# Ordering and semaphore counts of the Pool-side three-way split of the value heads

A Trainium2 kernel in raw Bass, reviewed for correctness before it was run.

## The reference

~~~python
import numpy as np
import jax
import jax.numpy as jnp
def _softmax(x, axis=-1):
    return jax.nn.softmax(x, axis=axis)
def _gelu(x):
    return jax.nn.gelu(x, approximate=True)
def _silu(x):
    return jax.nn.silu(x)
def _sigmoid(x):
    return jax.nn.sigmoid(x)
def _layernorm(x, axis=-1, eps=1e-05):
    m = jnp.mean(x, axis=axis, keepdims=True)
    v = jnp.var(x, axis=axis, keepdims=True)
    return (x - m) / jnp.sqrt(v + eps)
def _scatter_add(tgt, idx, src, axis=0):
    return tgt.at[idx].add(src)
def _segment_sum(src, seg, n):
    return jax.ops.segment_sum(src, seg, n)
kernel_name = 'mk_gnn_resnorm_d1_gnn_r8_9e3543'
def setup_inputs(seed: int=0):
    np.random.seed(seed)
    _w = jnp.asarray
    def _rec_inputs():
        import jax
        import jax.numpy as jnp
        _gk = jax.random.key(seed)
        x = -0.0005963 + 1.001 * jax.random.normal(jax.random.fold_in(_gk, 1), (384, 1024), jnp.float32)
        src = jax.random.randint(jax.random.fold_in(_gk, 2), (6144,), 0, 384, jnp.int32)
        dst = jax.random.randint(jax.random.fold_in(_gk, 3), (6144,), 0, 384, jnp.int32)
        _o = jnp.argsort(dst, stable=True)
        src = src[_o]
        dst = dst[_o]
        edge_type_5 = jax.random.randint(jax.random.fold_in(_gk, 12), (6144,), 0, 5, jnp.int32)
        return (x, src, dst, edge_type_5)
    x, src, dst, edge_type_5 = _rec_inputs()
    def _L0_gnn_setup():
        import jax, jax.numpy as jnp
        import numpy as np
        N = 384
        E = 12288
        IN_F = 1024
        OUT_F = 1024
        H = 16
        D = OUT_F // H
        NUM_ETYPES = 4
        def _build_mask(edge_index, edge_type, edge_type_weights, dtype):
            src, dst = (edge_index[0], edge_index[1])
            w = jax.nn.softplus(edge_type_weights)
            mask = jnp.full((N, N), -jnp.inf, dtype=dtype)
            mask = mask.at[src, dst].set(w[edge_type - 1])
            diag = jnp.diagonal(mask)
            idx = jnp.arange(N)
            mask = mask.at[idx, idx].set(jnp.where(jnp.isneginf(diag), w[3], diag))
            return mask
        key = jax.random.key(seed)
        ks = jax.random.split(key, 20)
        p = lambda k, shape: jax.random.normal(k, shape, dtype=jnp.float32) * 0.02
        return {'x': jax.random.normal(ks[0], (N, IN_F), dtype=jnp.float32), 'edge_index': jax.random.randint(ks[1], (2, E), 0, N), 'edge_type': jax.random.randint(ks[2], (E,), 1, NUM_ETYPES + 1), 'edge_type_weights': jnp.ones((NUM_ETYPES,), jnp.float32) + 0.1 * jax.random.normal(ks[3], (NUM_ETYPES,), dtype=jnp.float32), 'wq': p(ks[4], (OUT_F, IN_F)), 'bq': p(ks[5], (OUT_F,)), 'wk': p(ks[6], (OUT_F, IN_F)), 'bk': p(ks[7], (OUT_F,)), 'wv': p(ks[8], (OUT_F, IN_F)), 'bv': p(ks[9], (OUT_F,)), 'wiq': p(ks[10], (OUT_F, OUT_F)), 'biq': p(ks[11], (OUT_F,)), 'wik': p(ks[12], (OUT_F, OUT_F)), 'bik': p(ks[13], (OUT_F,)), 'wiv': p(ks[14], (OUT_F, OUT_F)), 'biv': p(ks[15], (OUT_F,)), 'wo': p(ks[16], (OUT_F, OUT_F)), 'bo': p(ks[17], (OUT_F,))}
    _L0_gnn_all = _L0_gnn_setup()
    _L0_gnn_in = {k: v for k, v in _L0_gnn_all.items() if k in ('edge_type_weights', 'wq', 'bq', 'wk', 'bk', 'wv', 'bv', 'wiq', 'biq', 'wik', 'bik', 'wiv', 'biv', 'wo', 'bo')}
    del _L0_gnn_all
    return {'x': x, 'src': src, 'dst': dst, 'edge_type_5': edge_type_5, 'L0_gnn_edge_type_weights': _L0_gnn_in['edge_type_weights'], 'L0_gnn_wq': _L0_gnn_in['wq'], 'L0_gnn_bq': _L0_gnn_in['bq'], 'L0_gnn_wk': _L0_gnn_in['wk'], 'L0_gnn_bk': _L0_gnn_in['bk'], 'L0_gnn_wv': _L0_gnn_in['wv'], 'L0_gnn_bv': _L0_gnn_in['bv'], 'L0_gnn_wiq': _L0_gnn_in['wiq'], 'L0_gnn_biq': _L0_gnn_in['biq'], 'L0_gnn_wik': _L0_gnn_in['wik'], 'L0_gnn_bik': _L0_gnn_in['bik'], 'L0_gnn_wiv': _L0_gnn_in['wiv'], 'L0_gnn_biv': _L0_gnn_in['biv'], 'L0_gnn_wo': _L0_gnn_in['wo'], 'L0_gnn_bo': _L0_gnn_in['bo']}
def reference(x, src, dst, edge_type_5, L0_gnn_edge_type_weights, L0_gnn_wq, L0_gnn_bq, L0_gnn_wk, L0_gnn_bk, L0_gnn_wv, L0_gnn_bv, L0_gnn_wiq, L0_gnn_biq, L0_gnn_wik, L0_gnn_bik, L0_gnn_wiv, L0_gnn_biv, L0_gnn_wo, L0_gnn_bo):
    import jax
    import jax.numpy as jnp
    def _L0_gnn_ref(x, edge_index, edge_type, edge_type_weights, wq, bq, wk, bk, wv, bv, wiq, biq, wik, bik, wiv, biv, wo, bo):
        import jax, jax.numpy as jnp
        import numpy as np
        N = 384
        E = 12288
        IN_F = 1024
        OUT_F = 1024
        H = 16
        D = OUT_F // H
        NUM_ETYPES = 4
        def _build_mask(edge_index, edge_type, edge_type_weights, dtype):
            src, dst = (edge_index[0], edge_index[1])
            w = jax.nn.softplus(edge_type_weights)
            mask = jnp.full((N, N), -jnp.inf, dtype=dtype)
            mask = mask.at[src, dst].set(w[edge_type - 1])
            diag = jnp.diagonal(mask)
            idx = jnp.arange(N)
            mask = mask.at[idx, idx].set(jnp.where(jnp.isneginf(diag), w[3], diag))
            return mask
        q = x @ wq.T + bq
        k = x @ wk.T + bk
        v = x @ wv.T + bv
        q2 = (q @ wiq.T + biq).reshape(N, H, D).transpose(1, 0, 2)
        k2 = (k @ wik.T + bik).reshape(N, H, D).transpose(1, 0, 2)
        v2 = (v @ wiv.T + biv).reshape(N, H, D).transpose(1, 0, 2)
        mask = _build_mask(edge_index, edge_type, edge_type_weights, x.dtype)
        scale = 1.0 / np.sqrt(D).astype(np.float32)
        scores = jnp.einsum('hnd,hmd->hnm', q2, k2) * scale + mask[None]
        attn = jax.nn.softmax(scores, axis=-1)
        out = jnp.einsum('hnm,hmd->hnd', attn, v2)
        out = out.transpose(1, 0, 2).reshape(N, OUT_F)
        return out @ wo.T + bo
    edge_index = jnp.stack([src, dst])
    x = _layernorm(x + _L0_gnn_ref(x, edge_index, edge_type_5, L0_gnn_edge_type_weights, L0_gnn_wq, L0_gnn_bq, L0_gnn_wk, L0_gnn_bk, L0_gnn_wv, L0_gnn_bv, L0_gnn_wiq, L0_gnn_biq, L0_gnn_wik, L0_gnn_bik, L0_gnn_wiv, L0_gnn_biv, L0_gnn_wo, L0_gnn_bo), axis=-1)
    return x
_drawn_inputs = setup_inputs
def setup_inputs(seed=0):
    import zlib
    import numpy as np
    out = dict(_drawn_inputs(seed))
    spreads = {}
    factors = {'L0_gnn_edge_type_weights': 28.539,
     'L0_gnn_wq': 5.221,
     'L0_gnn_bq': 8.0,
     'L0_gnn_wk': 5.217,
     'L0_gnn_bk': 64.0,
     'L0_gnn_bv': 7.157,
     'L0_gnn_wiq': 5.218,
     'L0_gnn_biq': 8.0,
     'L0_gnn_wik': 5.209,
     'L0_gnn_bik': 64.0,
     'L0_gnn_biv': 4.508,
     'L0_gnn_bo': 2.875}
    for name, (base, spread) in spreads.items():
        noise = np.random.default_rng([zlib.crc32(name.encode()), seed]).standard_normal(out[name].shape)
        drawn = base * np.exp(spread * noise) if base else spread * noise
        out[name] = jnp.asarray(drawn.astype(out[name].dtype))
    for name, factor in factors.items():
        out[name] = (out[name] * factor).astype(out[name].dtype)
    return out
~~~

## The kernel before

This version failed with a data race:

~~~text
RaceCondition: Single-core race (core 0)
WRITE(v_rest) without proper synchronization with prior op READ(v_rest) which is Pool instruction #70, but this WRITE is only synchronized with Pool instructions through #69.
Prior Instruction I-542 :  PL TensorTensor wait:S[v_step]>=2 out=[dt.bfloat16@vp_set+128:[[2304, 128], [192, 6], [1, 64]]] in=[dt.float32@v_rest_set:[[384, 128], [1, 384]], dt.bfloat16@vp_set+64:[[2304, 128], [192, 6], [1, 64]]] op=AluOpType.subtract  update:S[vp_done]++1
Current Instruction I-561 :  PL TensorTensor out=[dt.float32@v_rest_set:[[384, 128], [1, 128]]] in=[dt.float32@shared_set:R[Pool_tmp_568][[5376, 128], [1, 128]], dt.bfloat16@vp_set+1152:[[2304, 128], [192, 2], [1, 64]]] op=AluOpType.subtract 
~~~

Parts that the change does not touch are left out, as marked.

~~~python
from contextlib import ExitStack
import concourse.bass as bass
import numpy as np
from concourse import mybir
F32 = mybir.dt.float32
F32R = mybir.dt.float32r
BF16 = mybir.dt.bfloat16
FP16 = mybir.dt.float16
I32 = mybir.dt.int32
ACT = mybir.ActivationFunctionType
ALU = mybir.AluOpType
AX_X = mybir.AxisListType.X
ds = bass.ds
P = 128
N = 384
NT = N // P
F = 1024
KT = F // P
HEADS = 16
D = F // HEADS
PAIRS = HEADS // 2
HALF = 512
ETYPES = 4
LN_EPS = 1e-5
E = 6144
CHUNKS = E // P
GC = 8
GROUPS = CHUNKS // GC
GE = GC * P
WC = 4
WINDOWS = CHUNKS // WC
BEYOND = float(1 << 18)
RING = 4
L1_TILES = 3 * KT
IV_TILE = L1_TILES
PAIR_TILE = IV_TILE + KT
WO_TILE = PAIR_TILE + 2 * PAIRS
TILES = WO_TILE + KT
LAST_TILES = TILES - RING
SCORE_PLACE = 3
VALUES_FROM = 5
LEAD = 2
POOL_TILE = PAIR_TILE + LEAD
FIRST_TILES = 2
WARM_UP = 9
START = N + FIRST_TILES * P
HALVES = (slice(0, HALF), slice(HALF, F))
V2_PIECES = [[(2 * n + h, HALVES[h]) for h in range(2)] for n in range(NT)]
OUT_PIECES = [[(6, HALVES[0]), (7, HALVES[1])], [(0, HALVES[0]), (1, HALVES[1])],
              [(3, HALVES[0]), (5, slice(HALF, F - HALF // 2)), (2, slice(F - HALF // 2, F))]]
NEG = -3.0e38
UP = float(1 << 15)
SCALE = 1.0 / 8.0
def gnn_layer(nc, start, x_rows, weights, bias_cols, bias_rows, edge_weights, edge_cols, edge_rows,
              key_rows, mask_cells, out):
    with ExitStack() as ctx:
        def sb(name, shape, dt):
            return ctx.enter_context(nc.sbuf_tensor(name, shape, dt))
        def sem(name):
            return ctx.enter_context(nc.semaphore(name))
# ... lines 61 to 79 left out
        tables, used = [], 0
        for width in (F, P, 3 * CHUNKS, 2 * P, P, CHUNKS, CHUNKS, CHUNKS, 5 * CHUNKS, CHUNKS):
            tables.append(scratch[:, used:used + width])
            used += width
        row, zeros, ec_flat, er_flat, er_key_flat, key, cell_flat, cell_value, one_value_flat, n_later = tables
        ec = ec_flat.bitcast(I32).rearrange("p (a c) -> p a c", a=3)
        er = er_flat[0:CHUNKS, :].bitcast(I32).rearrange("c (a e) -> c a e", a=2)
        er_key = er_key_flat[0:CHUNKS, :]
        cell = cell_flat.bitcast(I32)
        one_value = one_value_flat.rearrange("p (v c) -> p v c", v=5)
        planes = [scratch[:, NT * N * i:NT * N * (i + 1)].bitcast(FP16) for i in range(3)]
        plane_hi = planes[0].rearrange("p (h b n) -> p h b n", h=2, b=NT)
        turned_hi, turned_lo = (p.rearrange("p (h b m q) -> p h b m q", h=2, b=NT, m=NT) for p in planes[1:])
        bcol = sb("bcol", [P, L1_TILES + 2 * PAIRS], F32)
        neg_max, row_sum, row_inv = (sb(n, [P, 2 * NT], F32) for n in ("neg_max", "row_sum", "row_inv"))
        downs = sb("downs", [P, NT], F32)
        stats = sb("stats", [P, NT, 18], F32)
        mean_var = sb("mean_var", [P, NT, 2], F32)
        std = sb("std", [P, NT], F32)
        rstd, shift = sb("rstd", [P, NT], F32), sb("shift", [P, NT], F32)
        h_hi_flat, h_lo_flat = (h[:, :, :].rearrange("p b n -> p (b n)") for h in (h_hi, h_lo))
        plane_lo = [probs_flat[:, NT * N * h:NT * N * h + NT * N // 2].bitcast(FP16).rearrange("p (b n) -> p b n", b=NT)
                    for h in range(2)]
        def w_part(t, s, cols):
            if isinstance(t, int) and t >= LAST_TILES:
                place = slice((t - LAST_TILES) * F + cols.start, (t - LAST_TILES) * F + cols.stop)
                return h_hi_flat[:, place], h_lo_flat[:, place]
            return w_hi[:, s, cols], w_lo[:, s, cols]
        def start_raw(k):
            return shared[:, START * k:START * (k + 1)]
        def x_raw(k):
            return start_raw(k)[:, 0:N]
        def first_raw(k):
            return start_raw(k)[:, N:START].rearrange("p (t c) -> p t c", t=FIRST_TILES)
        def first_part(w, k):
            return w[:, 0:FIRST_TILES, k * P:(k + 1) * P]
        keyb = probs_flat[:, 0:2 * GE].rearrange("p (s e) -> p s e", s=2)
        bo_row = probs_flat[:, 0:F]
        res_flat = res[:, :, :].rearrange("p a b -> p (a b)")
        later = res_flat[:, 0:WC * P // 2].bitcast(BF16)
        unread = res_flat[:, GE:2 * GE].bitcast(mybir.dt.uint8).rearrange("p (s e) -> p s e", s=8)
        ew, ew_abs, ew_exp, ew_ln, ew_pos, soft = (
            sb(n, [P, ETYPES], F32) for n in ("ew", "ew_abs", "ew_exp", "ew_ln", "ew_pos", "soft"))
        att_half, att_sum = (sb(n, [P, N], F32)[:, :] for n in ("att_half", "att_sum"))
        bank = [ctx.enter_context(nc.psum_tensor(f"bank{i}", [P, HALF], F32)) for i in range(8)]
        acc = bank[6:8]
        layer_acc = bank[4:8]
        score_bank = bank[0:6]
        ROW_TILES = (0, 2, 4, 1, 3, 5)
        out_bank = [bank[i] for i in (2, 4)]
        def v_pair(a):
            return v2[:, :, ds(a * P, P)].rearrange("p n (h d) -> p n h d", h=2)
        def v_part(par, z):
            return vp[:, par, :, :, z * D:(z + 1) * D]
        raw_loaded = [sem(f"raw_loaded{s}") for s in range(RING)]
        start_loaded = [sem(f"start_loaded{k}") for k in range(KT)]
        small_loaded = sem("small_loaded")
        edges_loaded = sem("edges_loaded")
        scratch_stored = sem("scratch_stored")
        table_made, table_filled = sem("table_made"), sem("table_filled")
        values_ready = sem("values_ready")
        cells_ready, cells_stored = sem("cells_ready"), sem("cells_stored")
        mask_loaded = sem("mask_loaded")
        rows_loaded = sem("rows_loaded")
        res_loaded = sem("res_loaded")
        biv_loaded, bo_loaded = sem("biv_loaded"), sem("bo_loaded")
        x_hi_done, x_lo_done = sem("x_hi_done"), sem("x_lo_done")
        w_hi_done, w_lo_dve, w_lo_pool = sem("w_hi_done"), sem("w_lo_dve"), sem("w_lo_pool")
        first_w_loaded = sem("first_w_loaded")
        first_hi, first_lo = sem("first_hi"), sem("first_lo")
        third_half_loaded, third_half_hi, third_half_lo = (
            sem(n) for n in ("third_half_loaded", "third_half_hi", "third_half_lo"))
        tile_done = sem("tile_done")
        acc_hi, pair_hi = sem("acc_hi"), sem("pair_hi")
        acc_free = sem("acc_free")
        consts = sem("consts")
        consts_dve = sem("consts_dve")
        edge_prep = sem("edge_prep")
        softplus_ln = sem("softplus_ln")
        v2_acc, v2_ready = sem("v2_acc"), sem("v2_ready")
        vp_hi_done, vp_done = sem("vp_hi_done"), sem("vp_done")
        scores_seen = sem("scores_seen")
        scores_ready, masked, exp_done = (sem(n) for n in ("scores_ready", "masked", "exp_done"))
        pv_done = sem("pv_done")
        v_step = sem("v_step")
        inv_ready, plane_hi_done, plane_lo_done = (
            sem(n) for n in ("inv_ready", "plane_hi_done", "plane_lo_done"))
        turned_hi_landed, turned_lo_landed = (
            [sem(f"{n}{h}") for h in range(2)] for n in ("turned_hi_landed", "turned_lo_landed"))
        half_done, sum_done = sem("half_done"), sem("sum_done")
        att_hi_done, att_lo_done = sem("att_hi_done"), sem("att_lo_done")
        res_ready = sem("res_ready")
        y_ready, var_ready, std_ready, rstd_ready, out_act, out_dve = (
            sem(n) for n in ("y_ready", "var_ready", "std_ready", "rstd_ready", "out_act", "out_dve"))
        stored = sem("stored")
        dve_step = sem("dve_step")
        act_step = sem("act_step")
        pool_step = sem("pool_step")
        block = ctx.enter_context(nc.Block())
        @block.sync
        def _(sp):
            def ring_tile(s):
                sp.dma_start(w_raw[:, s, :], weights[s, :, :]).then_inc(raw_loaded[s], 16)
            def load_tile(t, s):
                sp.wait_ge(w_hi_done, t - RING + 1)
                if t - RING >= POOL_TILE:
                    sp.wait_ge(w_lo_pool, t - RING + 1 - POOL_TILE)
                else:
                    sp.wait_ge(w_lo_dve, t - RING + 1)
                sp.dma_start(w_raw[:, s, :], weights[ds(t, 1), :, :].rearrange("a p n -> (a p) n"))\
                  .then_inc(raw_loaded[s], 16)
            def load_rows(g, slot):
                sp.dma_start(keyb[:, slot, :], key_rows[ds(g, 1), :].to_broadcast([P, GE]))\
                  .then_inc(rows_loaded, 16)
            def start_block(k):
                sp.dma_start(start_raw(k), start[k, :, :]).then_inc(start_loaded[k], 16)
            def third_tile(h):
                sp.dma_start(w_raw[:, FIRST_TILES, HALVES[h]], weights[FIRST_TILES, :, HALVES[h]])\
                  .then_inc((third_half_loaded, raw_loaded[FIRST_TILES])[h], 16)
            sp.dma_start(start_raw(0)[:, N:START], start[0, :, N:START]).then_inc(first_w_loaded, 16)
            start_block(1)
            start_block(3)
            for k in range(5, KT):
                start_block(k)
            for h in range(2):
                third_tile(h)
            sp.dma_start(er[:, :, :], edge_rows).then_inc(edges_loaded, 16)
            sp.dma_start(ec[:, :, :], edge_cols).then_inc(edges_loaded, 16)
            sp.dma_start(ew[:, :], edge_weights.to_broadcast([P, ETYPES])).then_inc(small_loaded, 16)
            sp.dma_start(bcol[:, :], bias_cols).then_inc(small_loaded, 16)
            ring_tile(3)
            for s in range(FIRST_TILES):
                load_tile(RING + s, s)
            sp.wait_ge(edge_prep, 1)
            sp.dma_start(key_rows.rearrange("g (c e) -> (g c) e", e=P), er_key[:, :]).then_inc(scratch_stored, 16)
            sp.wait_ge(scratch_stored, 16)
            sp.wait_ge(w_lo_dve, FIRST_TILES)
            sp.wait_ge(x_lo_done, KT)
            load_rows(0, 0)
            for s in range(FIRST_TILES, RING):
                load_tile(RING + s, s)
            sp.wait_ge(rows_loaded, 16)
            load_rows(1, 1)
            sp.wait_ge(table_made, 1)
            sp.dma_start(mask_cells.rearrange("(t p n) a -> p t (n a)", t=NT, p=P), mask[:, :, :])\
              .then_inc(table_filled, 16)
            def turn(a, h):
                if a:
                    sp.wait_ge(pv_done, NT * a)
                sp.wait_ge(plane_hi_done, 2 * NT * a + NT * (h + 1))
                sp.dma_start_transpose(turned_hi[:, h, :, :, :].rearrange("p b m q -> p (b m) q"),
                                       plane_hi[:, h, :, :].rearrange("p b n -> p (b n)"))\
                  .then_inc(turned_hi_landed[h], 16)
                sp.wait_ge(plane_lo_done, 2 * NT * a + NT * (h + 1))
                sp.dma_start_transpose(turned_lo[:, h, :, :, :].rearrange("p b m q -> p (b m) q"),
                                       plane_lo[h].rearrange("p b n -> p (b n)"))\
                  .then_inc(turned_lo_landed[h], 16)
            for t in range(2 * RING, TILES):
                load_tile(t, t % RING)
                g, s = divmod(t, RING)
                if s == 1 and g < GROUPS:
                    sp.wait_ge(rows_loaded, 16 * g)
                    sp.wait_ge(cells_ready, g - 1)
                    load_rows(g, g % 2)
                if t == IV_TILE + RING + LEAD:
                    sp.wait_ge(cells_ready, GROUPS)
                    sp.dma_start(res[:, :, :], x_rows).then_inc(res_loaded, 16)
                    sp.dma_start(bo_row, bias_rows[1:2, :].to_broadcast([P, F])).then_inc(bo_loaded, 16)
                if t == RING * GROUPS - 1:
                    sp.dma_start(row[:, :], bias_rows[0:1, :].to_broadcast([P, F])).then_inc(biv_loaded, 16)
                a, odd = divmod(t - PAIR_TILE - 2 * RING - 1, 2)
                if a >= 0 and not odd:
                    for h in range(2):
                        turn(a, h)
            for h in range(2):
                turn(PAIRS - 1, h)
            for n in range(NT):
                for h, half in enumerate(HALVES):
                    if n < NT - 1:
                        sp.wait_ge(out_act, 2 * n + h + 1)
                    else:
                        sp.wait_ge((out_dve, out_act)[h], (1, 2 * n + 1)[h])
                    sp.dma_start(out[n * P:(n + 1) * P, half], res[:, n, half]).then_inc(stored, 16)
            sp.wait_ge(stored, 16 * 2 * NT)
        @block.gpsimd
        def _(pool):
            nc.gpsimd.memset(later[:, :], 1.0).then_inc(pool_step, 1)
            nc.gpsimd.memset(ident[:, :], 0.0).then_inc(pool_step, 1)
            pool.wait_ge(pool_step, 2)
            nc.gpsimd.affine_select(out=later[:, :], in_=later[:, :], compare_op=ALU.is_gt, fill=0.0, base=0,
                                    pattern=[[1, WC * P]], channel_multiplier=-1).then_inc(consts, 1)
            nc.gpsimd.affine_select(out=ident[:, :], in_=ident[:, :], compare_op=ALU.not_equal, fill=1.0, base=0,
                                    pattern=[[1, P]], channel_multiplier=-1).then_inc(consts, 1)
            def low_part(t, s):
                pool.wait_ge(w_hi_done, t + 1)
                cols = slice(0, F)
                hi, lo = w_part(t, s, cols)
                nc.gpsimd.tensor_tensor(lo, w_raw[:, s, cols], hi.bitcast(F32), ALU.subtract)\
                    .then_inc(w_lo_pool, 1)
            def v_low(a, par):
                pool.wait_ge(vp_hi_done, a + 1)
                for n in range(NT):
                    ins = nc.gpsimd.tensor_tensor(v_rest[:, n, :].rearrange("p (h d) -> p h d", h=2),
                                                  v_pair(a)[:, n, :, :], v_part(par, 0)[:, n, :, :], ALU.subtract)
                ins.then_inc(v_step, 1)
                rest = v_rest[:, :, :].rearrange("p n (h d) -> p (n h) d", h=2)
                middle, low = (v_part(par, z).rearrange("p n h d -> p (n h) d") for z in (1, 2))
                pool.wait_ge(v_step, 2 * a + 1)
                nc.gpsimd.tensor_copy(middle, rest).then_inc(v_step, 1)
                pool.wait_ge(v_step, 2 * a + 2)
                nc.gpsimd.tensor_tensor(low, rest, middle, ALU.subtract).then_inc(vp_done, 1)
            def att_low(a):
                pool.wait_ge(att_hi_done, a + 1)
                nc.gpsimd.tensor_tensor(att_lo[:, ds(a, 1), :].rearrange("p a n -> p (a n)"), att_sum,
                                        att_hi[:, ds(a, 1), :].rearrange("p a n -> p (a n)").bitcast(F32),
                                        ALU.subtract).then_inc(att_lo_done, 1)
            pool.wait_ge(table_filled, 16)
            pool.wait_ge(values_ready, 1)
            for w in range(WINDOWS):
                if w % (GC // WC) == 0:
                    pool.wait_ge(cells_ready, w // (GC // WC) + 1)
                if w:
                    pool.wait_ge(cells_stored, 16 * WC * w)
                for c in range(WC * w, WC * (w + 1)):
                    nc.gpsimd.indirect_dma_start(
                        out=mask_cells, out_offset=bass.IndirectOffsetOnAxis(ap=cell[:, c:c + 1], axis=0),
                        in_=cell_value[:, c:c + 1], in_offset=None, bounds_check=N * N - 1, oob_is_err=False)\
                        .then_inc(cells_stored, 16)
            pool.wait_ge(cells_stored, 16 * CHUNKS)
            pool.dma_start(mask[:, :, :], mask_cells.rearrange("(t p n) a -> p t (n a)", t=NT, p=P))\
                .then_inc(mask_loaded, 16)
            def step(j, par):
                t = PAIR_TILE + 2 * j
                s0 = (2 * par + LEAD) % RING
                low_part(t + LEAD, s0)
                if isinstance(j, int) and j == 0:
                    pool.wait_ge(res_loaded, 16)
                    pool.wait_ge(bo_loaded, 16)
                    for n in range(NT):
                        nc.gpsimd.tensor_tensor(res[:, n, :], res[:, n, :], bo_row, ALU.add).then_inc(res_ready, 1)
                low_part(t + LEAD + 1, s0 + 1)
                if not (isinstance(j, int) and j < 1):
                    v_low(j - 1, 1 - par)
                if not (isinstance(j, int) and j < 2):
                    att_low(j - 2)
            step(0, 0)
            step(1, 1)
            with pool.Fori(1, PAIRS // 2) as jj:
                step(2 * jj, 0)
                step(2 * jj + 1, 1)
            low_part(WO_TILE + 2, 2)
            low_part(WO_TILE + 3, 3)
            v_low(PAIRS - 1, 1)
            for i in range(RING):
                if i == 1:
                    att_low(PAIRS - 2)
                low_part(LAST_TILES + i, i)
            att_low(PAIRS - 1)
        @block.scalar
        def _(act):
            act.dma_start(x_raw(0), start[0, :, 0:N]).then_inc(start_loaded[0], 16)
            for k in (2, 4):
                act.dma_start(start_raw(k), start[k, :, :]).then_inc(start_loaded[k], 16)
            act.wait_ge(consts_dve, 1)
            nc.scalar.activation(std[:, 0:1], zeros[:, 0:1], ACT.Copy)
            def high_part(t, s, raws):
                act.wait_ge(raw_loaded[s], 16 * (raws - 1 if s < FIRST_TILES else raws))
                nc.scalar.activation(w_part(t, s, slice(0, F))[0], w_raw[:, s, :], ACT.Copy).then_inc(w_hi_done, 1)
            def split(t, s, raws):
                act.wait_ge(tile_done, t - RING + 1)
                high_part(t, s, raws)
            def start_high(k):
                act.wait_ge(start_loaded[k] if k else first_w_loaded, 16)
                nc.scalar.activation(first_part(w_hi, k), first_raw(k), ACT.Copy)\
                    .then_inc(*((first_hi, 1) if k < KT - 1 else (w_hi_done, FIRST_TILES)))
                act.wait_ge(start_loaded[k], 16)
                nc.scalar.activation(x_hi[:, k, :], x_raw(k), ACT.Copy).then_inc(x_hi_done, 1)
            def third_high(h):
                act.wait_ge((third_half_loaded, raw_loaded[FIRST_TILES])[h], 16)
                nc.scalar.activation(w_hi[:, FIRST_TILES, HALVES[h]], w_raw[:, FIRST_TILES, HALVES[h]], ACT.Copy)\
                    .then_inc((third_half_hi, w_hi_done)[h], 1)
            for k in range(KT):
                start_high(k)
            for h in range(2):
                third_high(h)
            act.wait_ge(small_loaded, 32)
            nc.scalar.activation(ew_abs[:, :], ew[:, :], ACT.Abs).then_inc(act_step, 1)
            act.wait_ge(act_step, 1)
            nc.scalar.activation(ew_exp[:, :], ew_abs[:, :], ACT.Exp, scale=-1.0).then_inc(act_step, 1)
            act.wait_ge(act_step, 2)
            nc.scalar.activation(ew_ln[:, :], ew_exp[:, :], ACT.Ln, bias=1.0).then_inc(softplus_ln, 1)
            def group(g, first=False):
                for s in range(RING):
                    t = RING * g + s
                    if not (first and s == 0):
                        high_part(t + LEAD, (s + LEAD) % RING, g + 1 + (s + LEAD) // RING)
                    act.wait_ge(tile_done, t + 1)
                    nc.scalar.activation(h_hi[:, ds(t, 1), :].rearrange("p a n -> p (a n)"), layer_acc[s][:, 0:N],
                                         ACT.Identity, bias=bcol[:, ds(t, 1)]).then_inc(acc_hi, 1)
            group(0, first=True)
            with act.Fori(1, GROUPS) as g:
                group(g)
            for t in range(IV_TILE, PAIR_TILE):
                split(t + LEAD, (t + LEAD) % RING, (t + LEAD) // RING + 1)
                if t == IV_TILE + RING:
                    nc.scalar.activation(ew_abs[:, 0:1], zeros[:, 0:1], ACT.Exp)
            def evacuate(t, u, slot, which):
                act.wait_ge(tile_done, t + 1)
                nc.scalar.activation((q_hi, k_hi)[which][:, slot, :], acc[which][:, 0:N],
                                     ACT.Identity, bias=bcol[:, ds(u, 1)]).then_inc(pair_hi, 1)
            def att_half_out(a, h):
                act.wait_ge(pv_done, NT * a + NT)
                here, there = slice(h * D, (h + 1) * D), slice((1 - h) * D, (2 - h) * D)
                nc.scalar.activation(att_half[here, :], out_bank[h][there, 0:N], ACT.Copy, scale=1.0 / UP)\
                    .then_inc(half_done, 1)
            def att_high(a):
                act.wait_ge(sum_done, 2 * a + 2)
                nc.scalar.activation(att_hi[:, ds(a, 1), :].rearrange("p a n -> p (a n)"), att_sum,
                                     ACT.Copy).then_inc(att_hi_done, 1)
            def v_high(a, par):
                nc.scalar.activation(v_part(par, 0), v_pair(a), ACT.Copy).then_inc(vp_hi_done, 1)
            def exps(a, places):
                for place in places:
                    act.wait_ge(masked, 2 * NT * a + (place + 1))
                    nc.scalar.activation(probs[:, place, :], probs[:, place, :], ACT.Exp,
                                         bias=neg_max[:, place:place + 1], scale=-1.0,
                                         accum_out=row_sum[:, place:place + 1]).then_inc(exp_done, 1)
            def high_planes(a, places):
                for place in places:
                    h, b = divmod(place, NT)
                    if b == 0:
                        if not (isinstance(a, int) and a == 0):
                            act.wait_ge(turned_hi_landed[h], 16 * a)
                        act.wait_ge(inv_ready, 2 * a + (h + 1))
                    nc.scalar.activation(plane_hi[:, h, b, :], probs[:, place, :], ACT.Copy,
                                         scale=row_inv[:, place:place + 1]).then_inc(plane_hi_done, 1)
            def softmax(a):
                exps(a, range(0, 4))
                high_planes(a, (0,))
                exps(a, (4,))
                high_planes(a, (1,))
                exps(a, (5,))
                high_planes(a, range(2, 6))
            def step(j, par, first=0):
                t = PAIR_TILE + 2 * j
                a = j - 1
                s0 = (2 * par + LEAD) % RING
                raws = (t + LEAD) // RING + 1 if isinstance(j, int) else first
                attend = not (isinstance(j, int) and j < 1)
                more = not (isinstance(j, int) and j < 2)
                split(t + LEAD, s0, raws)
                if attend:
                    if isinstance(j, int) and a == 0:
                        act.wait_ge(v2_ready, 2 * NT)
                    v_high(a, 1 - par)
                split(t + LEAD + 1, s0 + 1, raws)
                if attend:
                    softmax(a)
                evacuate(t, L1_TILES + 2 * j, par, 0)
                if more:
                    for h in range(2):
                        att_half_out(j - 2, h)
                    att_high(j - 2)
                evacuate(t + 1, L1_TILES + 1 + 2 * j, par, 1)
            step(0, 0)
            step(1, 1)
            with act.Fori(1, PAIRS // 2) as jj:
                step(2 * jj, 0, first=jj + (PAIR_TILE + LEAD) // RING + 1)
                step(2 * jj + 1, 1, first=jj + (PAIR_TILE + 2 + LEAD) // RING + 1)
            a = PAIRS - 1
            split(WO_TILE + 2, 2, (WO_TILE + 2) // RING + 1)
            v_high(a, 1)
            split(WO_TILE + 3, 3, (WO_TILE + 3) // RING + 1)
            softmax(a)
            for h in range(2):
                att_half_out(a - 1, h)
            act.wait_ge(tile_done, WO_TILE)
            for i in range(RING):
                if i == 1:
                    att_high(a - 1)
                high_part(LAST_TILES + i, i, LAST_TILES // RING + 1)
            for h in range(2):
                att_half_out(a, h)
            att_high(a)
            for n in range(NT):
                act.wait_ge(var_ready, n + 1)
                nc.scalar.activation(std[:, n:n + 1], mean_var[:, n, 1:2], ACT.Sqrt, bias=LN_EPS)\
                    .then_inc(std_ready, 1)
                act.wait_ge(rstd_ready, n + 1)
                for half in HALVES if n < NT - 1 else HALVES[1:]:
                    nc.scalar.activation(res[:, n, half], res[:, n, half], ACT.Identity, bias=shift[:, n:n + 1],
                                         scale=rstd[:, n:n + 1]).then_inc(out_act, 1)
        @block.vector
        def _(dve):
            steps = [0, 0]
            def then_settle(ins):
                steps[1] += 1
                ins.then_inc(dve_step, 1)
                dve.wait_ge(dve_step, steps[0] + steps[1])
            def new_part(before):
                steps[0], steps[1] = before, 0
            nc.vector.memset(zeros[:, :], 0.0).then_inc(consts_dve, 1)
            nc.vector.memset(mask[:, :, :], NEG).then_inc(acc_free, 2)
            nc.vector.memset(downs[:, :], 1.0 / UP)
            nc.vector.memset(att_half, 0.0).then_inc(att_lo_done, 1)
            def low_part(t, s):
                dve.wait_ge(w_hi_done, t + 1)
                cols = slice(0, F)
                hi, lo = w_part(t, s, cols)
                nc.vector.tensor_tensor(lo, w_raw[:, s, cols], hi.bitcast(F32), ALU.subtract)\
# ... lines 490 to 580 left out
            STEPS_PER_GROUP = GC
# ... lines 582 to 613 left out
            def mask_scores(a, place):
                i = ROW_TILES[place]
                if place % NT == 0 and not (isinstance(a, int) and a == 0):
                    dve.wait_ge(turned_lo_landed[place // NT], 16 * a)
                dve.wait_ge(scores_ready, 2 * NT * a + (i + 1))
                dve.sem_inc(scores_seen, 1)
                nc.vector.tensor_tensor_reduce(out=probs[:, place, :], in0=score_bank[i][:, 0:N],
                                               in1=mask[:, i // 2, :], scale=-SCALE, scalar=3.0e38, op0=ALU.add,
                                               op1=ALU.min, accum_out=neg_max[:, place:place + 1]).then_inc(masked, 1)
            def invert(a, h):
# ... lines 624 to 626 left out
                then_settle(nc.vector.reciprocal(row_inv[:, cols], row_inv[:, cols]))
                dve.sem_inc(inv_ready, 1)
            def low_planes(a, places):
                for place in places:
# ... lines 631 to 637 left out
            def attention(a):
                if isinstance(a, int) and a == 0:
                    dve.wait_ge(mask_loaded, 16)
                    dve.wait_ge(res_ready, NT)
# ... lines 642 to 648 left out
            def step(j, par):
                t = PAIR_TILE + 2 * j
                a = j - 1
                more = not (isinstance(j, int) and j < 2)
                if isinstance(j, int) and j < 1:
                    evacuate_pair(L1_TILES + 2 * j, par, 0)
                else:
# ... lines 656 to 661 left out
            SOFTMAX_STEPS = 4
# ... lines 663 to 693 left out
        def _(pe):
            def tile_ready(t, pair_tile=False):
                if pair_tile and not (isinstance(t, int) and t < POOL_TILE):
                    pe.wait_ge(w_lo_pool, t + 1 - POOL_TILE)
                else:
# ... lines 699 to 704 left out
            def by_nodes(pieces, t, left_hi, left_lo, start, stop):
                last = []
                for i, (left, which) in enumerate(((left_hi, 0), (left_hi, 1), (left_lo, 0))):
                    for b, cols in pieces:
                        ins = pe.matmul(bank[b][:, 0:cols.stop - cols.start], left,
                                        w_part(t, t % RING, cols)[which],
                                        start=(start and i == 0), stop=(stop and i == 2))
                        if i == 2:
                            last.append(ins)
# ... lines 714 to 717 left out
            for k in range(KT):
                cols = slice(k * P, (k + 1) * P)
                def first_products(w, x):
                    for t in range(FIRST_TILES):
                        ins = pe.matmul(layer_acc[t][:, 0:N], w[:, t, cols], x[:, k, :],
                                        start=(k == 0 and w is w_hi and x is x_hi), stop=(k == KT - 1 and x is x_lo))
                        if k == KT - 1 and x is x_lo:
                            ins.then_inc(tile_done, 1)
                pe.wait_ge(*((first_hi, k + 1) if k < KT - 1 else (w_hi_done, FIRST_TILES)))
# ... lines 727 to 732 left out
            def group(g, slots=range(RING)):
                for s in slots:
                    t = RING * g + s
                    if isinstance(g, int) and t == FIRST_TILES:
                        pe.wait_ge(third_half_lo, 1)
                    else:
                        tile_ready(t)
                    if not isinstance(g, int):
                        pe.wait_ge(acc_free, t - RING + 3)
                    for k in range(KT):
                        if isinstance(g, int) and t == FIRST_TILES and k == KT // 2:
                            tile_ready(t)
                        ins = by_outputs(layer_acc[s][:, 0:N], s, k, x_hi[:, k, :], x_lo[:, k, :])
# ... lines 746 to 765 left out
            def scores(a, par):
                for b in range(NT):
                    q = slice(b * P, (b + 1) * P)
                    for left, right in ((q_hi, k_hi), (q_hi, k_lo), (q_lo, k_hi)):
                        for h in range(2):
                            here = slice(h * D, (h + 1) * D)
                            ins = pe.matmul(score_bank[2 * b + h][:, 0:N], left[here, par, q], right[here, par, :],
                                            start=(left is q_hi and right is k_hi), stop=(left is q_lo))
                            if left is q_lo:
                                ins.then_inc(scores_ready, 1)
            def values(a, par, m):
                if m == 0:
                    pe.wait_ge(vp_done, a + 1)
                    if isinstance(a, int) and a == PAIRS - 1:
                        pe.wait_ge(sum_done, 2 * a)
                    else:
# ... lines 782 to 796 left out
            def step(j, par):
                start = isinstance(j, int) and j < 1
                more = not (isinstance(j, int) and j < 2)
                a = j - 1
                t = PAIR_TILE + 2 * j
                for which in range(2):
                    tile_ready(t + which, pair_tile=True)
                    pe.wait_ge(acc_free, L1_TILES + 2 * j + (which + 1))
                    for k in range(KT):
# ... lines 806 to 809 left out
                        if start:
                            continue
                        if which == 0 and k == SCORE_PLACE:
                            pe.wait_ge(acc_free, L1_TILES + 2 + 2 * j)
                            if isinstance(a, int) and a == 0:
                                pe.wait_ge(v2_ready, 2 * NT)
                            scores(a, 1 - par)
                        if which == 0 and more and k >= VALUES_FROM:
                            values(j - 2, par, k - VALUES_FROM)
            step(0, 0)
# ... lines 820 to 866 left out
_OUT = (N, F)
def kernel(x, src, dst, edge_type_5, L0_gnn_edge_type_weights, L0_gnn_wq, L0_gnn_bq, L0_gnn_wk, L0_gnn_bk,
# ... lines 869 to 897 left out
    args = [nc.dram_tensor(n, v.shape, mybir.dt.from_np(v.dtype), kind="ExternalInput").ap()
            for n, v in arrays.items()]
    key_rows = nc.dram_tensor("key_rows", (GROUPS, GE), F32, kind="Internal").ap()
    mask_cells = nc.dram_tensor("mask_cells", (N * N, 1), F32, kind="Internal").ap()
    out = nc.dram_tensor("out", _OUT, F32, kind="ExternalOutput").ap()
# ... lines 903 to 906 left out
~~~

## The change

Each pair of value heads is split into three bf16 parts, and the Pool engine, which makes parts 1 and 2, goes through one fp32 buffer, `v_rest`, for every pair. The change makes each later pair wait until the previous pair's last subtraction has finished before `v_rest` is filled again. Inside a pair, `v_step` now advances by three instead of two: once for the subtractions, once from the Pool queue itself after the wait, and once for the copy. The two waits are renumbered to match.

~~~diff
--- before.py
+++ after.py
@@ -276,18 +276,21 @@
                 hi, lo = w_part(t, s, cols)
                 nc.gpsimd.tensor_tensor(lo, w_raw[:, s, cols], hi.bitcast(F32), ALU.subtract)\
                     .then_inc(w_lo_pool, 1)
             def v_low(a, par):
+                if not (isinstance(a, int) and a == 0):
+                    pool.wait_ge(vp_done, a)
                 pool.wait_ge(vp_hi_done, a + 1)
                 for n in range(NT):
                     ins = nc.gpsimd.tensor_tensor(v_rest[:, n, :].rearrange("p (h d) -> p h d", h=2),
                                                   v_pair(a)[:, n, :, :], v_part(par, 0)[:, n, :, :], ALU.subtract)
                 ins.then_inc(v_step, 1)
                 rest = v_rest[:, :, :].rearrange("p n (h d) -> p (n h) d", h=2)
                 middle, low = (v_part(par, z).rearrange("p n h d -> p (n h) d") for z in (1, 2))
-                pool.wait_ge(v_step, 2 * a + 1)
+                pool.wait_ge(v_step, 3 * a + 1)
+                nc.gpsimd.sem_inc(v_step, 1)
                 nc.gpsimd.tensor_copy(middle, rest).then_inc(v_step, 1)
-                pool.wait_ge(v_step, 2 * a + 2)
+                pool.wait_ge(v_step, 3 * a + 3)
                 nc.gpsimd.tensor_tensor(low, rest, middle, ALU.subtract).then_inc(vp_done, 1)
             def att_low(a):
                 pool.wait_ge(att_hi_done, a + 1)
                 nc.gpsimd.tensor_tensor(att_lo[:, ds(a, 1), :].rearrange("p a n -> p (a n)"), att_sum,
~~~

## The check

The check is the build for the chip, then a run in the instruction-level simulator with its race detector on. The run must end, and the outputs must be finite and agree with the reference within bounds. The ways it can end:

A. it passes
B. a data race: two accesses to the same memory (SBUF, PSUM or DRAM) that nothing orders, a PSUM bank conflict among them
C. a semaphore race: a wait that different increments can meet, or an increment or clear that is not ordered with a wait and can change what the wait sees
D. deadlock or hang: instructions wait on each other for ever, whether the build finds the cycle, the simulator stops, or the run times out
E. NaN or inf turns up in an output or on the way
F. wrong values: finite, but they differ from the reference by more than the check allows
G. a read of memory that was never written or still holds another tile's data, or an access out of bounds
H. the build refuses the kernel: no space, an operand or instruction that the hardware rules do not allow, or a check of the builder such as low-precision accumulation
I. the chip stops the program with an error

## The review, before the run

**The reported race on `v_rest`.** The last reader of `v_rest` in pair a-1 is the `low` subtraction, and it carries `.then_inc(vp_done, 1)`. Pair a now begins with `pool.wait_ge(vp_done, a)` when a > 0. Only that subtraction is seen to raise `vp_done`, once per pair, so value a means pairs 0 to a-1 are finished. The copy's read came earlier and is covered by the wait on `v_step`. For pair 1 the wait is for 1, which is exactly the read the detector named as instruction #70. The wait precedes all three subtractions, so n = 0, 1 and 2 are all covered.

Without such a wait the race detector reports this pair, as the printed message shows.

**Counts on `v_step`.**
- Each call adds one from the third subtraction, one from `sem_inc` and one from the copy, so it stands at 3a on entry.
- The wait for 3a+1 needs the subtraction. `sem_inc` comes after that wait on the same queue and cannot satisfy it.
- After it the value is 3a+2. The wait for 3a+3 therefore needs the copy to finish, so `low` reads a complete `middle`.
- For a = 0 the waits are 1 and 3. For a = 1 they are 4 and 6. For a = 7 they are 22 and 24, and 24 is the final total.
- If either increment were missing, the second wait could not be met. No surplus increment lets it pass early.

**`sem_inc` as a queue operation.** The Trainium skill's "PSUM — Partial Sum Buffer" warns that a sequencer-only increment does not signal completion of earlier engine work. Here it follows a wait on the subtraction's own increment and is never used alone as evidence of completion. DVE already uses the same form: `dve.wait_ge(scores_ready, ...)`, then `dve.sem_inc(scores_seen, 1)`, then an engine instruction. No consumer of the extra step is visible, so it looks redundant, but it does no harm.

**Trips.** Pair 0 comes from `step(1, 1)` with an integer a, so the new wait is skipped. The loop with jj = 1 to 3 gives pairs 1 to 6, and the tail calls `v_low(PAIRS - 1, 1)`. Each pair is handled once and in order.

**Deadlock.** `vp_done >= a` depends only on a Pool instruction already issued in an earlier call. It adds no edge to another engine. PE still waits for `vp_done` at a+1, and those increments are unchanged.

**Reuse of `vp`.** Pair a writes the same parity as pair a-2.
- ACT's previous step runs `att_half_out(a - 2, h)`, which waits for `pv_done` at `NT * a + NT` for that earlier pair. Only then does ACT run `v_high(a)` and raise `vp_hi_done`.
- Pool waits for `vp_hi_done` at a+1, so its writes of parts 1 and 2 follow PE's reads.
- Part 0 is protected from Pool's old reads by the chain Pool `vp_done`, PE `values`, `pv_done`, ACT.

**Reads of `v2`.** ACT waits for `v2_ready` at `2 * NT` before pair 0. Pool inherits this through `vp_hi_done`.

**Tail.** Pool's `low_part(LAST_TILES)`, `att_low(PAIRS - 2)` and later tiles match ACT's order of `high_part`, `att_high` and `high_part`. No cycle was found there.

**Shapes, dtypes, numerics.** No operand changes. Both operands of the copy and of `low` are the same views as before, the scratch is fp32 and the parts are bf16. The arithmetic is untouched.

**Build.** Waits computed from loop variables with factors such as `2 * NT * a` already exist on ACT and DVE, so `3 * a + 3` is nothing new in kind.

**Least trusted place.** Execution beyond pair 1 was not reached by the failed run, so later sharing of `att_sum`, `probs` and the planes is unproven. Some of the DVE and PE code for those buffers is not shown. Within the changed block, the extra `sem_inc` on a semaphore also raised by engine instructions deserves a second look, but the counts above settle it.

Chances: A 0.75, B 0.10, C 0.05, D 0.03, E 0.01, F 0.02, G 0.01, H 0.02, I 0.01.

Forecast: A.

## The result

The version failed with a data race.

~~~text
RaceCondition: Single-core race (core 0)
WRITE(scratch) without proper synchronization with prior op WRITE(scratch) that updates turned_hi_landed0 to 128, but this WRITE only waited on turned_hi_landed0 >= 112. Both are SDMA packets (numbered per (queue, engine) ring, over the whole run, in the order their producers registered them): prior is packets on HWDGE queue of SP (qSPDynamicHW) engines 0,1,2,3,4,5,6,7,8,9,10,11,12,13,14,15 (#104 on engine 0); current is packets on HWDGE queue of SP (qSPDynamicHW) engines 0,1,2,3,4,5,6,7,8,9,10,11,12,13,14,15 (#108 on engine 0): the two DMAs spray these bytes over their engines differently (or [cut]
Prior Instruction I-317 :  SP DmaTransposeAnt wait:S[plane_hi_done]>=45 out=[dt.float16@scratch_set+2304:[[6912, 128], [128, 9], [1, 128]]] in=[dt.float16@scratch_set:[[6912, 128], [1, 1152]]] tile_src_rows=16 tile_src_cols=128  update:S[turned_hi_landed0]+=16
Current Instruction I-327 :  SP DmaTransposeAnt wait:S[plane_hi_done]>=45 out=[dt.float16@scratch_set+2304:[[6912, 128], [128, 9], [1, 128]]] in=[dt.float16@scratch_set:[[6912, 128], [1, 1152]]] tile_src_rows=16 tile_src_cols=128  update:S[turned_hi_landed0]+=16
~~~

## The repair

A later version passed the same check. Against the failing version:

~~~diff
--- before.py
+++ after.py
@@ -245,20 +245,18 @@
                     sp.wait_ge(cells_ready, GROUPS)
                     sp.dma_start(res[:, :, :], x_rows).then_inc(res_loaded, 16)
                     sp.dma_start(bo_row, bias_rows[1:2, :].to_broadcast([P, F])).then_inc(bo_loaded, 16)
                 if t == RING * GROUPS - 1:
                     sp.dma_start(row[:, :], bias_rows[0:1, :].to_broadcast([P, F])).then_inc(biv_loaded, 16)
                 a, odd = divmod(t - PAIR_TILE - 2 * RING - 1, 2)
                 if a >= 0 and not odd:
                     for h in range(2):
                         turn(a, h)
-            for h in range(2):
-                turn(PAIRS - 1, h)
             for n in range(NT):
                 for h, half in enumerate(HALVES):
                     if n < NT - 1:
                         sp.wait_ge(out_act, 2 * n + h + 1)
                     else:
                         sp.wait_ge((out_dve, out_act)[h], (1, 2 * n + 1)[h])
                     sp.dma_start(out[n * P:(n + 1) * P, half], res[:, n, half]).then_inc(stored, 16)
             sp.wait_ge(stored, 16 * 2 * NT)
         @block.gpsimd
~~~

## Why

The fault is in the SP queue, in lines the change did not touch. Each pair's planes are meant to be transposed once by `turn(a, h)`, but the last pair is transposed twice.

The constants give `L1_TILES` = 24, `PAIR_TILE` = 32, `WO_TILE` = 48 and `TILES` = 56. The load loop is `for t in range(2 * RING, TILES):`, so t runs from 8 to 55. Inside it, `a, odd = divmod(t - PAIR_TILE - 2 * RING - 1, 2)` is divmod(t - 41, 2). The condition `if a >= 0 and not odd:` holds at t = 41, 43, 45, 47, 49, 51, 53 and 55, which gives a = 0 to 7. The last trip, t = 55, has therefore already issued `turn(7, 0)` and `turn(7, 1)`. After the loop, `for h in range(2):` with `turn(PAIRS - 1, h)` issues both again.

The message carries these numbers. Each high transpose adds 16 to `turned_hi_landed[h]`. The eighth one for h = 0, pair 7 in the loop, brings it to 128, which is the prior write. The current write is the ninth. Both show `plane_hi_done` >= 45, which is `2 * NT * a + NT * (h + 1)` = 42 + 3 for a = 7 and h = 0. Both write the same range, `scratch_set+2304`.

Nothing orders the ninth after the eighth. `turn` waits for `pv_done` at 21 and for `plane_hi_done` and `plane_lo_done`, all of which the first call has already met. It never waits for `turned_hi_landed`. What SP knows of that semaphore comes from other engines. ACT passes `act.wait_ge(turned_hi_landed[h], 16 * a)`, which is 112 for a = 7, before it writes pair 7's planes and raises `plane_hi_done`. This matches "only waited on turned_hi_landed0 >= 112". Between two different pairs that same chain supplies the missing wait. For a repeated pair it is one transpose short.

By the same reasoning the h = 1 transpose and both low transposes are also doubled. The run stopped at the first case, so those are not run.

The repair deletes the two lines after the loop, and that is its whole content. Pairs 0 to 7 are still turned once each by the loop, and the unordered write is gone. This is a cure, because the deleted transposes were surplus work. The version with this repair passed.

The change to `v_low` has nothing to do with this fault. The failing run reports no race on `v_rest`, and the passing version keeps the new `vp_done` wait, the `sem_inc` and the renumbered waits unchanged. The duplicate was already in the earlier version, which stopped at the `v_rest` race first.

The evidence does not settle which chain the detector used to arrive at 112. The PE code that reads the turned planes is left out, and PE's `pv_done` may carry the same knowledge. The end of the message is cut as well, so its remark on how the DMAs spread over the engines is not relied on.

## On a chip

It could do harm on a chip. The repeated transpose appears to write the same bytes, since no shown code changes the plane between the two. However, the Trainium skill's "DMA: Bandwidth & Descriptors" says that when two in-flight DMAs share a semaphore, early completions of the later one can fill a wait meant for the earlier one, so a PE wait for 128 on `turned_hi_landed[0]` could pass while part of pair 7 is still stale. Any such PE wait is in lines left out and no run shows the harm, so this rests on the skill page and the shown semaphore use.

## The review in hindsight

The review forecast A and missed the fault. Its trip count covered only Pool: "Each pair is handled once and in order." For `v_low` that holds. The same count was not made for another per-pair call that has both a loop and a tail, `turn` on SP.

"Tail. Pool's `low_part(LAST_TILES)`, `att_low(PAIRS - 2)` and later tiles match ACT's order" treated the tail as a matter between Pool and ACT and left out SP's.

The review did say that execution beyond pair 1 "was not reached by the failed run" and that the planes were "unproven". It put this under the least trusted place, but gave the missing DVE and PE code as the limit and then turned back to the extra `sem_inc` in the changed block. All the SP code needed was in view. Putting t = 55 into `divmod(t - PAIR_TILE - 2 * RING - 1, 2)` gives a = 7 and odd = 0, and the next lines after the loop call `turn(PAIRS - 1, h)` again. A total of nine increments on `turned_hi_landed[h]` for eight pairs would have shown it before any run.

Its account of `vp_done` and `v_step` was right, and the passing version keeps those lines.

## What to carry to other kernels

When a change cures a race that stopped a run early, the code past that point is still untested, so give every engine's later trips and tail the same count as the changed block. Where a loop issues work for a pair computed from the tile number and a tail issues the last pair, put the loop's final value into the formula and compare the total of increments with the number of pairs. A DMA whose only protection against its predecessor is a chain through the next item's producer is unprotected when the same item is issued twice.
